# A change to a kernel

A Trainium2 kernel in raw Bass. Each change is traced through the code before it is run; then its result is given, and at the end why.

## The inputs

From the reference program:

~~~python
kernel_name = 'mk_xattn_ffn_d4_seqx_r8_7ae67a'
~~~

The reference program's inputs, by name, type and shape:

~~~text
x: float32 [8, 256, 128]
ctx_1024: float32 [8, 256, 128]
fside_BxSxS2_0: float32 [8, 256, 256]
mask_BxSxS2_bk0: bool [8, 256, 256]
mask_Bx1xSxS2_ik1: int32 [8, 1, 256, 256]
mask_Bx1xSxS2_if1: int32 [8, 1, 256, 256]
L0_xattn_position_bias: float32 [16, 256, 256]
L0_xattn_Wq: float32 [1024, 128]
L0_xattn_Wk: float32 [1024, 128]
L0_xattn_Wv: float32 [1024, 128]
L0_xattn_Wo: float32 [128, 1024]
L0_ffn_keys: float32 [16, 128]
L0_ffn_w1: float32 [16, 512, 128]
L0_ffn_b1: float32 [16, 512]
L0_ffn_w2: float32 [16, 128, 512]
L0_ffn_b2: float32 [16, 128]
L0_ffn_rw: float32 [16, 128]
L0_ffn_rb: float32 [16]
L1_xattn_Wq: float32 [128, 128]
L1_xattn_bq: float32 [128]
L1_xattn_Wk: float32 [128, 128]
L1_xattn_bk: float32 [128]
L1_xattn_Wv: float32 [128, 128]
L1_xattn_bv: float32 [128]
L1_xattn_Wo: float32 [128, 128]
L1_xattn_bo: float32 [128]
L1_ffn_gate_w: float32 [8, 128]
L1_ffn_lb_bias: float32 [8]
L1_ffn_expert_gate_w: float32 [8, 64, 128]
L1_ffn_expert_up_w: float32 [8, 64, 128]
L1_ffn_expert_down_w: float32 [8, 128, 64]
L1_ffn_shared_gate_w: float32 [128, 128]
L1_ffn_shared_up_w: float32 [128, 128]
L1_ffn_shared_down_w: float32 [128, 128]
L2_ffn_gate_w: float32 [16, 128]
L2_ffn_w1: float32 [16, 64, 128]
L2_ffn_w2: float32 [16, 128, 64]
L2_ffn_sfc1: float32 [256, 128]
L2_ffn_sfc2: float32 [256, 128]
L2_ffn_sfc3: float32 [128, 256]
L3_xattn_Wq: float32 [128, 128]
L3_xattn_bq: float32 [128]
L3_xattn_Wk: float32 [128, 128]
L3_xattn_bk: float32 [128]
L3_xattn_Wv: float32 [128, 128]
L3_xattn_bv: float32 [128]
L3_xattn_Wo: float32 [128, 128]
L3_xattn_bo: float32 [128]
L3_ffn_fast_b: float32 [16, 16]
L3_ffn_w_fc: float32 [512, 128]
L3_ffn_w_proj: float32 [128, 512]
L3_ffn_u: float32 [512, 16]
L3_ffn_v: float32 [16, 128]
L3_ffn_gate: float32 []
~~~

## The kernel

This version passes the check below. Parts that the changes do not touch are left out, as marked.

~~~python
from collections import namedtuple
from contextlib import ExitStack
from itertools import product
import numpy as np
import concourse.bass as bass
from concourse import mybir
F32 = mybir.dt.float32
F16 = mybir.dt.float16
BF16 = mybir.dt.bfloat16
I32 = mybir.dt.int32
U32 = mybir.dt.uint32
U8 = mybir.dt.uint8
# ... lines 13 to 15 left out
P = 128
B = 8
S = 256
SB = S // P
D = 128
TILES = B * SB
CHUNK = 512
CT = CHUNK // P
CHUNKS = B * S // CHUNK
# ... lines 25 to 30 left out
E0, F0 = 16, 512
E1, I1 = 8, 64
E2, I2 = 16, 64
EMAX = 16
# ... lines 35 to 43 left out
    scale = base[None, :] ** (pos / 512.0)[:, None]
# ... lines 45 to 74 left out
        self.eng, self.sem, self.base, self.n = eng, sem, 0, 0
    def step(self, ins):
        ins.then_inc(self.sem, 1)
        self.n += 1
        return self
    def settle(self):
        self.eng.wait_ge(self.sem, self.base + self.n)
    def turn(self, i, per, first=0):
# ... lines 83 to 87 left out
def wait(eng, sem, value):
    if isinstance(value, int) and value <= 0:
        return
    eng.wait_ge(sem, value)
# ... lines 92 to 94 left out
def build(nc, io, out, upto=99):
    ctx = ExitStack()
    with ctx:
        def sem(name):
            return ctx.enter_context(nc.semaphore(name))
        psum = ctx.enter_context(nc.psum_tensor("bank", [P, 8 * 512], F32))
        bank = [psum[:, k * 512:(k + 1) * 512] for k in range(8)]
        width = 53100
        sbuf = ctx.enter_context(nc.sbuf_tensor("sbuf", [P, width], F32))
        top = [0]
        def take(shape, dt=F32):
            n = int(np.prod(shape))
            words = -(-n * mybir.dt.size(dt) // 32) * 8
            assert top[0] + words <= width, (top[0], words)
            flat = sbuf[:, top[0]:top[0] + words]
            top[0] += words
            flat = (flat if dt == F32 else flat.bitcast(dt))[:, 0:n]
            if len(shape) == 2:
                flat = flat.rearrange("p (a b) -> p a b", b=shape[1])
            if len(shape) == 3:
                flat = flat.rearrange("p (a b c) -> p a b c", b=shape[1], c=shape[2])
            return flat
        x = take([TILES, D])
        xn_t = take([B * S])
# ... lines 119 to 132 left out
        near = {name: take(shape) for name, shape in (("keys_t", [EMAX]), ("rw_t", [EMAX]), ("rb", [EMAX]), ("b2", [D]), ("at", [EMAX]))}
        g0, g0b, key2 = (take([EMAX]) for _ in range(3))
        phases = top[0]
        top[0] = 36800
        far = {}
        for name, shape in (
# ... lines 139 to 144 left out
            ("w_fc", [4, D]), ("w_proj", [F0]), ("u_t", [F0]), ("v", [D]), ("fast_b", [16]), ("gate", [1]),
            ("causal", [P // 2]), ("own", [HG]), ("block", [P]), ("turn", [4 * SB * D]),
        ):
            far[name] = take(shape)
# ... lines 149 to 161 stand in the diff
        x_steps = [0]
        programs = {"sync": [], "gpsimd": [], "scalar": [], "vector": [], "tensor": []}
        dve_chain = sem("dve_chain")
        chains = {}
        def dve(eng):
            if "v" not in chains:
                chains["v"] = Chain(eng, dve_chain)
            return chains["v"]
        def load_x(sp, k):
            tiles = slice(CT * k, CT * k + CT)
            sp.dma_start(x[:, tiles, :], io["x"][:, tiles, :]).then_inc(x_in[k], 16)
        def broadcast(name, rows):
            src = io[name]
            return src.partition_broadcast(P) if len(src.shape) == 1 else src.to_broadcast([P] + list(src.shape[1:]))
# ... lines 176 to 182 stand in the diff
                sp.dma_start(tile[0:src.shape[0]], src).then_inc(far_in, 16)
        nrm_dve = sem("nrm_stats")
        nrm_rstd = sem("nrm_rstd")
# ... lines 186 to 192 stand in the diff
        g_ready = sem("g_ready")
        g_turned = sem("g_turned")
# ... lines 195 to 197 left out
        top[0] = phases
# ... lines 199 to 216 left out
        body = top[0]
        class Norm:
# ... lines 219 to 224 left out
            def ready(self, k):
                return self.tbase + k + 1
# ... lines 227 to 238 left out
            def power(self, g, a, b):
                at = slice(SB * a, SB * b)
                g.wait_ge(nrm_dve, self.base + b)
                g.tensor_tensor(rstd[:, at], var[:, at], half[:, at], ALU.pow).then_inc(nrm_rstd, b - a)
            def scale(self, v, a, b, factor=None):
# ... lines 244 to 273 left out
        class Gate:
# ... lines 275 to 286 left out
            def logits(self, pe, h, to):
                a, z = self.parts[h]
                E = self.E
# ... lines 290 to 372 left out
            def totals(self, v):
                E = self.E
# ... lines 375 to 378 left out
            def total(self, pe, to):
                E = self.E
# ... lines 381 to 383 left out
            def mean(self, v, src):
                c = dve(v)
                E = self.E
# ... lines 387 to 394 left out
                last.then_inc(g_turned, 1)
            def turned(self, eng, k):
# ... lines 397 to 404 stand in the diff
                "projected",
                "evacuated",
# ... lines 407 to 427 left out
            HW = 2 * S
            JOBS, QK = 5, 4
# ... lines 430 to 440 left out
            if masked:
                raw_m = take([2, HW], I32)
                raw_b = take([2, HW])
                low = take([HW])
# ... lines 445 to 449 left out
            high = take([2, HW], F16)
# ... lines 451 to 479 left out
            def pool(g):
                def split_(b, k):
                    g.wait_ge(s["evacuated"], b * JOBS + k + 1)
                    n = k % 2
                    pair, kind = divmod(k, 2)
                    g.tensor_tensor(high[:, n, :], x32[:, n, :], split[:, kind:kind + 1].to_broadcast([P, HW]), ALU.mult)                     .then_inc(s["cast"], 1)
                    g.wait_ge(s["cast"], b * QK + k + 1)
                    if k == 0:
                        wait(g, s["weighed"], PER_BATCH * (b - 1))
                    g.tensor_tensor((qs, ks)[kind][b % 2][:, 2 * pair:2 * pair + 2, :],
                                    x32[:, n, :].rearrange("p (a b) -> p a b", b=S),
                                    high[:, n, :].rearrange("p (a b) -> p a b", b=S), ALU.add).then_inc(s["halved"], 1)
                for b in range(B):
                    for k in range(QK):
                        split_(b, k)
                    if gated and b == 1:
# ... lines 496 to 505 stand in the diff
                        lead.halves(g, b)
            def tensor(pe):
                pe.wait_ge(far_in, 16 * FAR_LOADS)
                def project(b, k):
                    if b == 0:
                        wait(pe, s["evacuated"], k - 1)
                    elif k == 0 and b >= 3:
                        pe.wait_ge(x_done, x0 + b - 2)
                    else:
                        pe.wait_ge(s["evacuated"], b * JOBS + k)
                    if k == 0:
                        pe.wait_ge(ctx_in[b % 2], b // 2 * 16 + 16)
                        pe.wait_ge(nrm_xt, nm.ready(b or late[0][0] - 1))
# ... lines 519 to 532 left out
                def scores(u):
# ... lines 534 to 537 left out
                    for m in range(SB):
                        for c, rows in enumerate(rows_of(n)):
                            last = pe.matmul(bank[S_BANK[c]][:, m * S:(m + 1) * S], qs[b % 2][rows, n // 2, m * P:(m + 1) * P],
                                             ks[b % 2][rows, n // 2, :], start=m == 0, stop=m == 1 and not masked,
                                             skip_group_check=True)
                    if masked:
                        if n == 0:
                            pe.wait_ge(s["masks"], 2 * b + 1)
                        for c in range(2):
                            last = pe.matmul(bank[S_BANK[c]][:, :], eye16, add_q[b % 2], start=False, stop=True,
                                             skip_group_check=True)
# ... lines 549 to 556 left out
                def weigh(u):
# ... lines 558 to 561 left out
                    for c, rows in enumerate(rows_of(n)):
                        sh = shift[rows, (u // 2) % 2, :].unsqueeze(1).to_broadcast([32, SB, S])
                        pe.matmul(bank[W_BANK[c]][:, :], drop[rows, HG + rows.start // 32, :], sh, start=True, stop=False,
                                  skip_group_check=True)
# ... lines 566 to 690 left out
                v.tensor_scalar(bqs, bq, DH ** -0.5, None, ALU.mult).then_inc(s["ready"], 1)
# ... lines 692 to 717 left out
                    v.tensor_scalar(part_of[:, :, :, 0], rm, FLOOR, None, ALU.max).then_inc(s["cut"], 1)
# ... lines 719 to 787 left out
        def wide_attention(nm, after, lead):
# ... lines 789 to 815 left out
            HW = 2 * S
            VS = DH0 + 2
            JOBS, QK, NP, AHEAD, BEHIND = 12, 8, PAIRS, 3, 2
# ... lines 819 to 929 left out
            def pool(g):
                g.wait_ge(eyes_ready, 1)
                nm.power(g, 0, 2)
                for k in range(GROUPS):
                    g.dma_start(bias_q[:, HG * k:HG * k + HG, :], io["bias0_q"][:, HG * k:HG * k + HG, :])\
                     .then_inc(biasq_in[k], 16)
                for p in range(2):
                    for k in range(2):
                        rest = val[p][:, :, k, :].rearrange("p t (h c) -> p t h c", c=VS)
                        for at in range(DH0, VS):
                            last = g.memset(rest[:, :, :, at:at + 1], 1.0 if k == 0 and at == DH0 else 0.0)
                    last.then_inc(s["vready"], 1)
                for k in range(1, CHUNKS):
                    nm.power(g, 2 * k, 2 * k + 2)
                def split_(b, k):
                    g.wait_ge(s["evacuated"], b * JOBS + k + 1)
                    to, _ = part_tiles(b, k)
                    g.tensor_tensor(to[1], like(x32[:, k % 2, :], to[1]), to[0], ALU.subtract).then_inc(s["halved"], 1)
                def low(u):
                    g.wait_ge(s["exps"], u + 1)
                    for c in range(2):
                        cols = slice(c * HW, (c + 1) * HW)
                        g.tensor_tensor(p_low[:, u % PROBS, cols], exps[:, u % 2, cols], p_high[:, u % PROBS, cols],
                                        ALU.subtract).then_inc(s["probs"], 1)
                for k in range(JOBS):
                    split_(0, k)
                for u in range(UNITS):
                    b, n = divmod(u, NP)
                    jobs = JOBS_AT[n] if b + 1 < B else ()
                    for k in jobs[:1]:
                        split_(b + 1, k)
                    if b and n == TURN_AT - 1:
                        after.power(g, b - 1, b)
                    low(u)
                    for k in jobs[1:]:
                        split_(b + 1, k)
                    if b == B - 1 and n < CHUNKS - 1:
                        if n == 0:
                            g.wait_ge(s["projected"], B * JOBS)
                        lead.halves(g, n)
# ... lines 970 to 1128 left out
            def scalar(act):
# ... lines 1130 to 1132 left out
                def project(b, k):
# ... lines 1134 to 1140 left out
                    scale = DH0 ** -0.5 if k < QK and k % 2 == 0 else 1.0
                    to, src = part_tiles(b, k)
# ... lines 1143 to 1154 left out
                def turn_out(T):
# ... lines 1156 to 1158 left out
                    act.activation(att_t[:, 2 * k:2 * k + 2, :], bank[TR][:, :].rearrange("p (n c) -> p n c", c=S),
                                   ACT.Copy).then_inc(s["att_t"], 1)
# ... lines 1161 to 1186 left out
            def vector(v):
# ... lines 1188 to 1194 left out
                nm.scale(v, 0, 2)
                for k in range(1, CHUNKS):
                    v.wait_ge(x_in[k], 16)
                    nm.stats(v, 2 * k, 2 * k + 2)
# ... lines 1199 to 1205 stand in the diff
                    v.wait_ge(mask_in[b % 2], b // 2 * 32 + 32)
                    if k == 1:
# ... lines 1208 to 1210 left out
                def scores(u):
# ... lines 1212 to 1214 left out
                    for j, m in product(range(2), range(SB)):
                        cols = slice(m * S, (m + 1) * S)
# ... lines 1217 to 1224 left out
                    v.tensor_scalar(part_of[:, :, :, 0], rm, FLOOR, None, ALU.max).then_inc(s["cut"], 1)
# ... lines 1226 to 1250 left out
                def out(b, m):
                    v.wait_ge(s["outed"], SB * b + m + 1)
                    xs = x[:, SB * b + m, :]
# ... lines 1254 to 1260 stand in the diff
                v.tensor_tensor(g0b, bank[TR][:, 0:E0], near["rb"], ALU.add)
                for u in range(AHEAD):
# ... lines 1263 to 1265 left out
                for u in range(UNITS):
# ... lines 1267 to 1278 left out
                    if b and n == TURN_AT - 2:
                        v.wait_ge(x_done, x0 + SB * b)
# ... lines 1281 to 1292 left out
                v.wait_ge(x_done, x0 + SB * B)
# ... lines 1294 to 1301 left out
        def experts0(nm, after, ahead):
# ... lines 1303 to 1324 left out
            LAG = 4
            BUFS = 8
            LOW_AHEAD, ADDED_AHEAD = 4, 2
            SCALE = 2.0 ** 8
# ... lines 1329 to 1334 left out
            x16 = take([2, B * S], F16)
# ... lines 1336 to 1345 left out
            hid = take([4, CHUNK])
            hid16 = [take([BUFS, CHUNK], F16) for _ in range(2)]
            assert top[0] <= 36800
            PASSES = ((0, 0), (0, 1), (1, 0))
# ... lines 1350 to 1354 left out
            def halves(g, k):
                c = slice(k * CHUNK, (k + 1) * CHUNK)
                if k == 0:
                    g.sem_inc(s["low"], LOW_AHEAD)
                g.wait_ge(nrm_xt, nm.ready(2 * k + 1))
                g.tensor_copy(x16[:, 0, c], xn_t[:, c]).then_inc(s["x16"], 1)
                g.wait_ge(s["x16"], 2 * k + 1)
                g.tensor_tensor(x16[:, 1, c], xn_t[:, c], x16[:, 0, c], ALU.subtract).then_inc(s["x16"], 1)
# ... lines 1363 to 1470 left out
            def pool(g):
                def low(i, u):
                    g.wait_ge(s["hidden"], i * TU + u + 1)
                    g.tensor_tensor(hid16[1][:, u % BUFS, :], hid[:, u % 4, :], hid16[0][:, u % BUFS, :], ALU.subtract)\
                     .then_inc(s["low"], 1)
                for u in range(TU):
                    if u == 5:
                        nm.power(g, B - 1, B)
                    if u == 9:
                        halves(g, CHUNKS - 1)
                    low(0, u)
                with g.Fori(1, PAIRS0 - 1) as i:
                    for u in range(TU):
                        low(i, u)
                for u in range(TU):
                    if u in (25, 29):
                        k = (u - 25) // 4
                        after.power(g, 2 * k, 2 * k + 2)
                    low(PAIRS0 - 1, u)
                for k in range(2, CHUNKS):
                    after.power(g, 2 * k, 2 * k + 2)
# ... lines 1492 to 1630 left out
        def routed_feed_forward(layer, nm, after, ahead):
# ... lines 1632 to 1641 left out
            E, NT = E1, 5
# ... lines 1643 to 1663 left out
            SPREADS, DOWNS, LOGITS, TOTALS, TURNED = (4, 5), (6, 7), 5, 7, 7
# ... lines 1665 to 1681 left out
            def halves(g, k):
                cols = slice(k * S, (k + 1) * S)
                g.wait_ge(nrm_xt, nm.ready(k))
                g.tensor_copy(x16[:, 0, cols], xn_t[:, cols]).then_inc(s["x16"], 1)
                g.wait_ge(s["x16"], 2 * k + 1)
                g.tensor_tensor(x16[:, 1, cols], xn_t[:, cols], x16[:, 0, cols], ALU.subtract).then_inc(s["x16"], 1)
# ... lines 1688 to 1747 left out
            def scalar(act):
                nm.copy(act, B - 1, B, bank[TURNED])
                gate.exps(act, 1)
                for k in range(CHUNKS):
                    gate.turned(act, k)
                    src = bank[SPREADS[k % 2]][0:E, :]
                    cols = slice(k * CHUNK, (k + 1) * CHUNK)
# ... lines 1755 to 1759 left out
            def vector(v):
                c = dve(v)
                def hidden(m):
# ... lines 1763 to 1772 left out
                def add(k):
                    v.wait_ge(s["down"], (k + 1) * NT)
                    xs = x[:, k * CT:(k + 1) * CT, :]
                    v.tensor_tensor(xs, bank[DOWNS[k % 2]][:, :].rearrange("p (t d) -> p t d", d=D), xs, ALU.add)\
                     .then_inc(x_done, 1)
                    v.wait_ge(x_done, x0 + k + 1)
                    after.stats(v, 2 * k, 2 * k + 2)
# ... lines 1780 to 1806 left out
            def pool(g):
                ahead["zeros"](g)
                for k in range(CHUNKS):
                    for b in (2 * k, 2 * k + 1):
                        ahead["keys"](g, b)
                    after.power(g, 2 * k, 2 * k + 2)
            def append_programs():
# ... lines 1814 to 1820 left out
        def gated_feed_forward(nm, after, ahead, tail):
            s = {k: sem("f2_" + k) for k in (
                "inner",
                "acted",
                "hidden",
                "down",
# ... lines 1827 to 1840 stand in the diff
            wg, wu, wd, spread = far["wg2"], far["wu2"], far["wd2"], far["expert"]
            top[0] = 29888
            x16 = take([2, B * S], F16)
# ... lines 1844 to 1858 stand in the diff
                g.wait_ge(s["w16"], 1)
# ... lines 1860 to 1862 left out
                g.wait_ge(s["w16"], 3)
# ... lines 1864 to 1870 stand in the diff
                    g.tensor_copy(to[:, 0, :], flat).then_inc(s["w16"], 1)
# ... lines 1872 to 1878 stand in the diff
                g.tensor_copy(x16[:, 0, cols], xn_t[:, cols]).then_inc(s["x16"], 1)
                g.wait_ge(s["x16"], 2 * k + 1)
                g.tensor_tensor(x16[:, 1, cols], xn_t[:, cols], x16[:, 0, cols], ALU.subtract).then_inc(s["x16"], 1)
            def turn_bank(k):
                return bank[(SPREADS if k < 2 else UPS)[k % 2]]
            def at_unit(c, t):
                return c * NT + tiles.index(t)
            def tensor(pe):
                def inner(m):
                    c, t = units[m]
                    if m % NT == 0:
                        pe.wait_ge(s["x16"], 4 * c + 4)
                    if m == 0:
                        pe.wait_ge(s["w16"], WEIGHTS)
                    if m >= 2:
                        pe.wait_ge(s["hidden"], m - 1)
                    if t == 0:
                        gate.ready(pe, c)
                    if t >= routed and c >= 2:
                        gate.ready(pe, 3)
                        pe.wait_ge(nrm_xt, after.ready(2 * c - 3))
                    cols = slice(c * CHUNK, (c + 1) * CHUNK)
# ... lines 1901 to 1903 left out
                    if t >= routed:
                        at = t - routed
                        for k, (w, xk) in enumerate(PASSES):
                            last = pe.matmul(bank[UPS[m % 2]][:, :], wu16[:, w, at * P:(at + 1) * P], x16[:, xk, cols],
                                             start=k == 0, stop=k == 2)
                    else:
                        last = pe.matmul(bank[SPREADS[m % 2]][:, :], spread16[0:ROWS, t * P:(t + 1) * P],
                                         gates16[0:ROWS, cols], start=True, stop=True)
# ... lines 1912 to 1926 stand in the diff
                        pe.wait_ge(nrm_xt, nm.ready(B - 2))
                        for k in range(2):
                            gate.turn(pe, k, turn_bank(k))
                    if m < len(units):
                        inner(m)
# ... lines 1932 to 1950 left out
            def scalar(act):
                def high(k):
                    gate.turned(act, k)
                    act.activation(gates16[HIGH, k * CHUNK:(k + 1) * CHUNK], turn_bank(k)[0:E, :], ACT.Copy)\
# ... lines 1955 to 1965 stand in the diff
                        gate.exps(act, 1)
                    if m == at_unit(1, 2):
                        for k in (2, 3):
                            high(k)
# ... lines 1970 to 1975 stand in the diff
                    cols = slice(k * CHUNK, (k + 1) * CHUNK)
                    v.wait_ge(s["gated"], k + 1)
                    v.tensor_tensor(gates16[LOW, cols], turn_bank(k)[0:E, :], gates16[HIGH, cols], ALU.subtract)\
                     .then_inc(g_t, 1)
# ... lines 1980 to 1987 stand in the diff
                        last = v.tensor_tensor(h, a, bank[SPREADS[m % 2]][:, :], ALU.mult)
                    last.then_inc(s["hidden"], 1)
# ... lines 1990 to 1997 stand in the diff
                    low(k)
                for m in range(len(units)):
                    hidden(m)
                    if m == at_unit(0, 4):
# ... lines 2002 to 2007 left out
                    if m == at_unit(0, 7):
                        gate.choose(v, 1)
                    if m == at_unit(1, 3):
                        for k in (2, 3):
# ... lines 2012 to 2018 stand in the diff
                        ahead["first"](v)
                    tail["vector"](v, m, bank[UPS[0]], bank[UPS[1]])
# ... lines 2021 to 2028 stand in the diff
            def append_programs():
                assert x_steps[0] == x0
                x_steps[0] += CHUNKS
                programs["sync"].append(sync)
                programs["tensor"].append(tensor)
                programs["scalar"].append(scalar)
# ... lines 2035 to 2050 stand in the diff
            scale = take([8])
            low = take([F0])
            fast = take([F0])
# ... lines 2054 to 2061 stand in the diff
                if step == 0:
                    pe.matmul(to[0:16, :], far["fast_b"][0:16, :], far["u_t"][0:16, :], start=True, stop=True)\
                      .then_inc(s["made_pe"], 1)
                if step == 1:
                    pe.wait_ge(s["made"], 1)
                    pe.matmul(to[:, :], far["v"][0:16, :], low[0:16, :], start=True, stop=True).then_inc(s["made_pe"], 1)
                if step == 2:
                    pe.wait_ge(s["made"], 3)
                    for t in range(4):
                        last = pe.transpose(to[:, t * P:(t + 1) * P], fc_e[:, t, :], eye)
                    last.then_inc(s["made_pe"], 1)
                if step == 3:
                    pe.wait_ge(s["made"], 5)
                    for t in range(4):
                        last = pe.transpose(to[:, t * P:(t + 1) * P], proj_e[:, t * P:(t + 1) * P], eye)
                    last.then_inc(s["made_pe"], 1)
            def ternary(v, n, step):
                c = dve(v)
                w, to, shape = ((far["w_fc"], fc_e, 4), (far["w_proj"], proj_e, 1))[n]
# ... lines 2081 to 2094 left out
                if step == 3:
                    c.step(v.tensor_scalar(t3, t3, -1.0, 1.0, ALU.max, ALU.min)).settle()
                    c.step(v.tensor_scalar(t3, t3, ROUND, ROUND, ALU.add, ALU.subtract))
                if step == 4:
                    c.step(v.tensor_tensor(t3, t3, w3, ALU.subtract))
                if step == 5:
                    c.step(v.tensor_tensor(t3, w3, t3, ALU.add))
# ... lines 2102 to 2107 stand in the diff
                if m == 7:
                    v.wait_ge(s["made_pe"], 2)
                    v.tensor_copy(fast, first[:, :]).then_inc(s["made"], 1)
                if 16 <= m <= 22:
# ... lines 2112 to 2118 stand in the diff
                if 27 <= m <= 33:
# ... lines 2120 to 2147 stand in the diff
                        inner(m)
                    if m >= LAG:
                        down(m - LAG)
                    if m == TURN_AT:
                        pe.wait_ge(nrm_xt, nm.ready(B - 2))
                        nm.turn(pe, B - 1, B, bank[TURNED])
# ... lines 2154 to 2177 stand in the diff
                    sp.dma_start(out[:, k * CT:(k + 1) * CT, :], x[:, k * CT:(k + 1) * CT, :]).then_inc(s["stored"], 16)
                sp.wait_ge(s["stored"], 16 * CHUNKS)
            def append_programs():
# ... lines 2181 to 2191 stand in the diff
                "keys",
                "ready",
# ... lines 2194 to 2200 left out
                "kept",
                "output",
# ... lines 2203 to 2209 stand in the diff
            C = P // 2
            top[0] = 18752
            tok = take([TILES, D])
            key = take([TILES, D])
            query = [take([SB, D]) for _ in range(2)]
# ... lines 2215 to 2238 left out
            def sync(sp):
                wait(sp, x_done, x0 - CHUNKS)
# ... lines 2241 to 2244 left out
            def zeros(g):
                g.wait_ge(x_done, x0 - CHUNKS)
# ... lines 2247 to 2255 left out
            def tensor(pe):
# ... lines 2257 to 2284 left out
                def mix(b, k):
# ... lines 2286 to 2290 left out
                    for t, j in product(range(SB), range(HG)):
                        for half, g in product(range(2), range(2 * k, 2 * k + 2)):
                            rows = slice(C * half, C * half + C)
                            at = j * GROUPS * 32 + 32 * g
                            last = pe.matmul(out_at(half)[32 * g:32 * g + 32, t * C:(t + 1) * C],
                                             val[b % 2][rows, t, at:at + 32], p[rows, HG * (g % 2) + j, t, :],
                                             start=t == j == 0, stop=j == HG - 1 and t == half == 0,
                                             skip_group_check=True)
# ... lines 2299 to 2371 left out
            def vector(v):
                c = dve(v)
                def mask(b, k):
# ... lines 2375 to 2377 left out
                    v.tensor_tensor(prob[(2 * b + k) % 4].rearrange("p h t c -> p (h t) c"),
                                    psum[:, 1024 * k:1024 * k + 1024].rearrange("p (n c) -> p n c", c=C),
                                    far["causal"].unsqueeze(1).to_broadcast([P, n, C]), ALU.mult)                     .then_inc(s["masked"], 1)
                def state(b):
                    v.wait_ge(s["state"], b + 1)
                    wait(v, s["output"], b - 1)
                    v.tensor_tensor(kept[b % 2], bank[5][:, 0:3 * P].rearrange("p (k d) -> p k d", d=P),
                                    far["block"].unsqueeze(1).to_broadcast([P, 3, P]), ALU.mult).then_inc(s["kept"], 1)
                def add(b):
                    v.wait_ge(s["back"], b + 1)
                    xs = x[:, b * SB:(b + 1) * SB, :]
                    v.tensor_tensor(xs, bank[6][:, S:2 * S].rearrange("p (t d) -> p t d", d=D), xs, ALU.add)                     .then_inc(x_done, 1)
                for b in range(B):
# ... lines 2391 to 2397 left out
                    if b:
                        v.wait_ge(x_done, x0 + b)
# ... lines 2400 to 2407 left out
                v.wait_ge(x_done, x0 + B)
# ... lines 2409 to 2413 left out
            def pool(g):
                g.wait_ge(x_done, x0)
                lead.weights(g)
                for b in range(B):
                    after.power(g, b, b + 1)
                    if b >= 2:
                        lead.halves(g, b - 2)
                for b in (B - 2, B - 1):
                    lead.halves(g, b)
            def rotate_first(v, k):
                if k in (1, 2):
                    rotate(v, k - 1)
            ahead["zeros"], ahead["keys"], ahead["rotate"] = zeros, keys, rotate_first
            programs["sync"].append(sync)
            programs["gpsimd"].append(pool)
            programs["tensor"].append(tensor)
            programs["scalar"].append(scalar)
            programs["vector"].append(vector)
        def sublayers():
            first, second, third = Norm(), Norm(), Norm()
            ahead = {}
# ... lines 2435 to 2446 left out
            sixth, seventh, eighth = Norm(), Norm(), Norm()
            ahead3 = {}
            tail = {}
            lead = gated_feed_forward(sixth, seventh, ahead3, tail)
            retention(fifth, beside, sixth, lead)
            yield
# ... lines 2453 to 2461 stand in the diff
                break
        block = ctx.enter_context(nc.Block())
        @block.sync
        def _(sp):
# ... lines 2466 to 2468 left out
        def _(g):
# ... lines 2470 to 2472 left out
        def _(act):
# ... lines 2474 to 2476 left out
        def _(v):
# ... lines 2478 to 2480 left out
        def _(pe):
# ... lines 2482 to 2542 left out
def kernel(**inputs):
# ... lines 2544 to 2547 left out
    io = {n: nc.dram_tensor(n, a.shape, mybir.dt.from_np(a.dtype), kind="ExternalInput").ap()
# ... lines 2549 to 2553 left out
~~~

## The check

Each version is built for the chip and then run in the instruction-level simulator with its race detector on. The run must end, and the outputs must be finite and agree with the reference within bounds. A version can fail by a data race, a semaphore race, a deadlock, NaN or inf, wrong values, a read of memory that it has not written, or a refusal by the build. The simulator fills memory that was never written with NaN and refuses most reads of bytes that still belong to an earlier tile. The race detector takes semaphore waits and drains, with what follows from them, as order. Queue order serves between TensorE's matmuls and transposes, except in the row-tile case below; on another engine it does not order a compute instruction's write after an earlier compute instruction's read, whatever the distance. It also counts as data races, when nothing orders them, two engines on one PSUM bank and 32-partition quadrant, reads included; two matmuls from different row tiles of one tiling mode into one bank and quadrant; and two Pool instructions in which different Q7 cores both read or both write the same 16 partitions, the cores being counted from each operand's start partition. A wait on an engine's compute instruction covers its earlier compute instructions. Most reads of SBUF or PSUM bytes last written under another tensor's name are refused, padding included.

## Change 1, to the kernel above

~~~diff
--- before.py
+++ after.py
@@ -149,13 +149,11 @@
         x_in = [sem(f"x_in{k}") for k in range(CHUNKS)]
         eye_in = sem("eye_in")
         const_in = sem("const_in")
-        near_in = sem("near_in")
         far_in = sem("far_in")
         w0_in = [sem(f"w0_in{k}") for k in range(4)]
         biast_in = [sem(f"biast_in{g}") for g in range(GROUPS)]
         biasq_in = [sem(f"biasq_in{g}") for g in range(GROUPS)]
         eyes_ready = sem("eyes_ready")
-        sp_step = sem("sp_step")
         far_loads = [0]
         FAR_LOADS = len(far)
         x_done = sem("x_done")
@@ -176,7 +174,7 @@
         def near_sync(sp):
             for name, tile in near.items():
                 src = broadcast(name, P) if name == "rb" else io[name]
-                sp.dma_start(tile[0:src.shape[0]], src).then_inc(near_in, 16)
+                sp.dma_start(tile[0:src.shape[0]], src).then_inc(const_in, 16)
         def far_sync(sp, some):
             for name, tile in some:
                 src = broadcast(name, P) if name == "lb1" else io[name]
@@ -186,7 +184,6 @@
         nrm_xn = sem("nrm_xn")
         nrm_turned = sem("nrm_turned")
         nrm_xt = sem("nrm_xt")
-        g_const = sem("g_const")
         g_psum = sem("g_psum")
         g_val = sem("g_val")
         g_exp = sem("g_exp")
@@ -397,8 +394,8 @@
                 eng.wait_ge(g_turned, self.base["turned"] + k + 1)
             def ready(self, eng, k):
                 eng.wait_ge(g_t, self.base["turned"] + k + 1)
-        def narrow_attention(layer, nm, late, ahead, after, lead=None):
-            gated = lead is not None
+        def narrow_attention(layer, nm, late, ahead, after, lead):
+            gated = layer == 1
             masked = layer == 1
             L = f"n{layer}_"
             s = {k: sem(L + k) for k in (
@@ -496,10 +493,9 @@
                         lead.weights(g)
                     if b >= 2:
                         after.power(g, b - 2, b - 1)
-                    if gated and b >= 3:
+                    if b >= 3:
                         lead.halves(g, b - 3)
-                if gated:
-                    lead.halves(g, B - 3)
+                lead.halves(g, B - 3)
                 for b in (B - 2, B - 1):
                     after.power(g, b, b + 1)
                     if gated:
@@ -1199,7 +1195,7 @@
                     if k >= 2:
                         nm.scale(v, 2 * k - 2, 2 * k)
                 nm.scale(v, B - 2, B)
-                v.wait_ge(const_in, 32)
+                v.wait_ge(const_in, 16 * (2 + len(near)))
                 v.tensor_copy(drop, drop_col.unsqueeze(2).to_broadcast([P, 2 * HG, P])).then_inc(eyes_ready, 1)
                 v.tensor_copy(eye16, eye).then_inc(eyes_ready, 1)
                 def masks(b, k):
@@ -1254,7 +1250,6 @@
                     v.tensor_tensor(xs, pr_bank("out", b, m)[:, 0:P], xs, ALU.add).then_inc(x_done, 1)
                 for k in range(2):
                     masks(0, k)
-                v.wait_ge(near_in, 16 * len(near))
                 v.scalar_tensor_tensor(g0, near["keys_t"], 2.0, near["rw_t"], ALU.mult, ALU.add)
                 v.scalar_tensor_tensor(key2, near["keys_t"], -1.0, near["keys_t"], ALU.mult, ALU.mult).then_inc(s["keys"], 1)
                 v.wait_ge(s["keys"], 2)
@@ -1827,14 +1822,16 @@
                 "x16",
                 "w16",
                 "gated",
+                "high",
+                "low",
             )}
             x0 = x_steps[0] + B
             E, NT = E2, 10
             routed = E // 2
             shared = NT - routed
             SCALE = 2.0 ** 8
-            LAG = 2
-            RING, HIDS = 4, 6
+            LAG = 4
+            RING, HIDS = 4, 8
             gate = Gate(2, nm)
             tiles = list(range(routed, NT)) + list(range(routed))
             units = [(c, t) for c in range(CHUNKS) for t in tiles]
@@ -1844,15 +1841,17 @@
             wg16, wu16 = take([2, NT * P], F16), take([2, shared * P], F16)
             spread16 = take([routed * P], F16)
             gates16 = take([B * S], F16)
-            assert top[0] <= 35072
+            wd16 = take([2, NT * D], F16)
+            assert top[0] <= 36800
             top[0] = body
             acted = take([RING, CHUNK])
-            hid = take([HIDS, CHUNK])
-            assert top[0] <= 17728
+            hid = take([RING, CHUNK])
+            hid16 = [take([HIDS, CHUNK], F16) for _ in range(2)]
+            assert top[0] <= 20800
             HIGH, LOW, ROWS = slice(0, E), slice(32, 32 + E), 64
             PASSES = ((0, 0), (0, 1), (1, 0))
             INNER, UPS, SPREADS, DOWNS, EARLY = (0, 1), (2, 3), (4, 5), (6, 7), 7
-            TURN_AT = 7
+            TURN_AT = 9
             def weights(g):
                 flat = spread[0:E].rearrange("p t c -> p (t c)")
                 g.memset(gates16[0:ROWS], 0.0).then_inc(s["w16"], 1)
@@ -1864,7 +1863,7 @@
                 g.tensor_copy(spread16[LOW], flat).then_inc(s["w16"], 1)
                 g.wait_ge(s["w16"], 4)
                 at = 4
-                for w, to, n in ((wg, wg16, NT), (wu, wu16, shared)):
+                for w, to, n in ((wg, wg16, NT), (wu, wu16, shared), (wd, wd16, NT)):
                     flat = w.rearrange("p t c -> p (t c)")
                     g.tensor_tensor(flat, flat, scale_col[:, 0:1].to_broadcast([P, n * P]), ALU.mult).then_inc(s["w16"], 1)
                     g.wait_ge(s["w16"], at + 1)
@@ -1872,7 +1871,7 @@
                     g.wait_ge(s["w16"], at + 2)
                     g.tensor_tensor(to[:, 1, :], flat, to[:, 0, :], ALU.subtract).then_inc(s["w16"], 1)
                     at += 3
-            WEIGHTS = 10
+            WEIGHTS = 13
             def halves(g, k):
                 cols = slice(k * S, (k + 1) * S)
                 g.wait_ge(nrm_xt, nm.ready(k))
@@ -1912,15 +1911,17 @@
                     last.then_inc(s["inner"], 1)
                 def down(m):
                     c, t = units[m]
-                    pe.wait_ge(s["hidden"], m + 1)
+                    pe.wait_ge(s["low"], m + 1)
                     first, last_ = t == tiles[0], t == tiles[-1]
                     if first:
                         pe.wait_ge(x_done, x0 + max(c - 1, 0))
                     if first and c == 1:
                         gate.read(pe, 1)
                     for j in range(CT):
-                        last = pe.matmul(bank[DOWNS[c % 2]][:, j * P:(j + 1) * P], hid[:, m % HIDS, j * P:(j + 1) * P],
-                                         wd[:, t, :], start=first and j == 0, stop=last_, skip_group_check=True)
+                        for k, (h, w) in enumerate(PASSES):
+                            last = pe.matmul(bank[DOWNS[c % 2]][:, j * P:(j + 1) * P],
+                                             hid16[h][:, m % HIDS, j * P:(j + 1) * P], wd16[:, w, t * D:(t + 1) * D],
+                                             start=first and j == k == 0, stop=last_ and k == 2, skip_group_check=True)
                     last.then_inc(s["down"], 1)
                 for m in range(len(units) + LAG):
                     if m == 2:
@@ -1955,11 +1956,17 @@
                        .then_inc(s["gated"], 1)
                 for k in range(2):
                     high(k)
+                def high_hidden(m):
+                    act.wait_ge(s["hidden"], m + 1)
+                    wait(act, s["down"], m - HIDS + 1)
+                    act.activation(hid16[0][:, m % HIDS, :], hid[:, m % RING, :], ACT.Copy).then_inc(s["high"], 1)
                 for m in range(len(units)):
                     act.wait_ge(s["inner"], m + 1)
                     wait(act, s["hidden"], m - RING + 1)
                     act.activation(acted[:, m % RING, :], bank[INNER[m % 2]][:, :], ACT.Silu, scale=1 / SCALE)\
                        .then_inc(s["acted"], 1)
+                    if m:
+                        high_hidden(m - 1)
                     if m == at_unit(0, 3):
                         nm.copy(act, B - 1, B, bank[EARLY])
                     if m == at_unit(0, 6):
@@ -1970,6 +1977,7 @@
                     if m >= NT and m % NT == TURN_AT:
                         c = m // NT - 1
                         after.copy(act, 2 * c, 2 * c + 2, bank[UPS[0]])
+                high_hidden(len(units) - 1)
             def vector(v):
                 c = dve(v)
                 def low(k):
@@ -1980,8 +1988,8 @@
                 def hidden(m):
                     _, t = units[m]
                     v.wait_ge(s["acted"], m + 1)
-                    wait(v, s["down"], m - HIDS + 1)
-                    a, h = acted[:, m % RING, :], hid[:, m % HIDS, :]
+                    wait(v, s["low"], m - RING + 1)
+                    a, h = acted[:, m % RING, :], hid[:, m % RING, :]
                     if t >= routed:
                         last = v.scalar_tensor_tensor(h, bank[UPS[m % 2]][:, :], 1 / SCALE, a, ALU.mult, ALU.mult)
                     else:
@@ -1990,8 +1998,8 @@
                 def add(k):
                     v.wait_ge(s["down"], (k + 1) * NT)
                     xs = x[:, k * CT:(k + 1) * CT, :]
-                    v.tensor_tensor(xs, bank[DOWNS[k % 2]][:, :].rearrange("p (t d) -> p t d", d=D), xs, ALU.add)\
-                     .then_inc(x_done, 1)
+                    v.scalar_tensor_tensor(xs, bank[DOWNS[k % 2]][:, :].rearrange("p (t d) -> p t d", d=D), 1 / SCALE, xs,
+                                           ALU.mult, ALU.add).then_inc(x_done, 1)
                     v.wait_ge(x_done, x0 + k + 1)
                     after.stats(v, 2 * k, 2 * k + 2)
                 for k in range(2):
@@ -2012,7 +2020,7 @@
                             low(k)
                     if m >= NT and m % NT == LAG + 1:
                         add(m // NT - 1)
-                    if m >= NT and m % NT == LAG + 2:
+                    if m >= NT and m % NT == LAG + 3:
                         k = m // NT - 1
                         after.scale(v, 2 * k, 2 * k + 2)
                     if m == at_unit(2, 6):
@@ -2021,8 +2029,14 @@
                 add(CHUNKS - 1)
                 after.scale(v, B - 2, B)
             def pool(g):
-                for k in range(CHUNKS):
-                    after.power(g, 2 * k, 2 * k + 2)
+                for m in range(len(units)):
+                    g.wait_ge(s["high"], m + 1)
+                    g.tensor_tensor(hid16[1][:, m % HIDS, :], hid[:, m % RING, :], hid16[0][:, m % HIDS, :], ALU.subtract)\
+                     .then_inc(s["low"], 1)
+                    if m >= NT and m % NT == LAG + 1:
+                        k = m // NT - 1
+                        after.power(g, 2 * k, 2 * k + 2)
+                after.power(g, B - 2, B)
             def sync(sp):
                 sp.wait_ge(x_done, x0)
                 ahead["sync"](sp)
@@ -2035,16 +2049,20 @@
                 programs["vector"].append(vector)
                 programs["gpsimd"].append(pool)
             return FeedLead(gate, weights, halves, append_programs)
+        EndLead = namedtuple("EndLead", "halves programs")
         def last_feed_forward(nm, tail):
-            s = {k: sem("f3_" + k) for k in ("inner", "acted", "hidden", "down", "made", "made_pe", "stored")}
+            s = {k: sem("f3_" + k) for k in ("inner", "acted", "hidden", "high", "low", "down", "x16", "made", "made_pe", "stored")}
             x0 = x_steps[0] + B
-            NT, LAG, RING = 4, 2, 4
+            NT, LAG, RING, HIDS = 4, 4, 4, 8
+            SCALE = 2.0 ** 8
+            PASSES = ((0, 0), (0, 1), (1, 0))
             units = [(c, t) for c in range(CHUNKS) for t in range(NT)]
-            top[0] = 35072
-            fc_t = take([F0])
-            proj_t = take([4, D])
-            assert top[0] <= 36800
-            top[0] = 17728
+            top[0] = 28864
+            fc16 = take([2, F0], F16)
+            proj16 = take([2, F0], F16)
+            assert top[0] <= 29888
+            x16 = take([2, B * S], F16)
+            top[0] = 20800
             fc_e = take([4, D])
             proj_e = take([F0])
             tern = take([F0])
@@ -2054,8 +2072,9 @@
             assert top[0] <= 24832
             top[0] = 24832
             acted = take([RING, CHUNK])
+            top[0] = body
             hid = take([RING, CHUNK])
-            assert top[0] <= 29888
+            hid16 = [take([HIDS, CHUNK], F16) for _ in range(2)]
             INNER, DOWNS, TURNED = (0, 1), (6, 7), 2
             TURN_AT = 6
             def make(pe, step, to):
@@ -2102,6 +2121,7 @@
                 if step == 6:
                     v.tensor_tensor(to3, t3, sc.unsqueeze(2).to_broadcast(wide), ALU.mult).then_inc(s["made"], 1)
             def make_vector(v, m, first, second):
+                c = dve(v)
                 if m == 3:
                     v.wait_ge(s["made_pe"], 1)
                     v.tensor_copy(low[0:16, :], first[0:16, :]).then_inc(s["made"], 1)
@@ -2112,7 +2132,9 @@
                     ternary(v, 0, m - 16)
                 if m == 26:
                     v.wait_ge(s["made_pe"], 3)
-                    v.scalar_tensor_tensor(fc_t, fast, far["gate"][:, 0:1], second[:, :], ALU.mult, ALU.add)\
+                    c.step(v.scalar_tensor_tensor(fast, fast, far["gate"][:, 0:1], second[:, :], ALU.mult, ALU.add)).settle()
+                    c.step(v.tensor_scalar(fc16[:, 0, :], fast, SCALE, None, ALU.mult)).settle()
+                    v.scalar_tensor_tensor(fc16[:, 1, :], fast, SCALE, fc16[:, 0, :], ALU.mult, ALU.subtract)\
                      .then_inc(s["made"], 1)
                 if m == 27:
                     v.wait_ge(s["made"], 4)
@@ -2120,28 +2142,40 @@
                     ternary(v, 1, m - 27)
                 if m == 37:
                     v.wait_ge(s["made_pe"], 4)
-                    v.tensor_copy(proj_t, second[:, :].rearrange("p (t d) -> p t d", d=D)).then_inc(s["made"], 1)
+                    c.step(v.tensor_scalar(proj16[:, 0, :], second[:, :], SCALE, None, ALU.mult)).settle()
+                    v.scalar_tensor_tensor(proj16[:, 1, :], second[:, :], SCALE, proj16[:, 0, :], ALU.mult, ALU.subtract)\
+                     .then_inc(s["made"], 1)
+            def halves(g, k):
+                cols = slice(k * S, (k + 1) * S)
+                g.wait_ge(nrm_xt, nm.ready(k))
+                g.tensor_copy(x16[:, 0, cols], xn_t[:, cols]).then_inc(s["x16"], 1)
+                g.wait_ge(s["x16"], 2 * k + 1)
+                g.tensor_tensor(x16[:, 1, cols], xn_t[:, cols], x16[:, 0, cols], ALU.subtract).then_inc(s["x16"], 1)
             def tensor(pe):
                 def inner(m):
                     c, t = units[m]
                     if m == 0:
                         pe.wait_ge(s["made"], 6)
                     if t == 0:
-                        pe.wait_ge(nrm_xt, nm.ready(2 * c + 1))
+                        pe.wait_ge(s["x16"], 4 * c + 4)
                     if m >= 2:
                         pe.wait_ge(s["hidden"], m - 1)
-                    pe.matmul(bank[INNER[m % 2]][:, :], fc_t[:, t * P:(t + 1) * P], xn_t[:, c * CHUNK:(c + 1) * CHUNK],
-                              start=True, stop=True).then_inc(s["inner"], 1)
+                    for k, (w, xk) in enumerate(PASSES):
+                        last = pe.matmul(bank[INNER[m % 2]][:, :], fc16[:, w, t * P:(t + 1) * P],
+                                         x16[:, xk, c * CHUNK:(c + 1) * CHUNK], start=k == 0, stop=k == 2)
+                    last.then_inc(s["inner"], 1)
                 def down(m):
                     c, t = units[m]
-                    pe.wait_ge(s["hidden"], m + 1)
+                    pe.wait_ge(s["low"], m + 1)
                     if t == 0:
                         pe.wait_ge(x_done, x0 + max(c - 1, 0))
                     if t == 0 and c == 1:
                         pe.wait_ge(nrm_xt, nm.ready(B - 2))
                     for j in range(CT):
-                        last = pe.matmul(bank[DOWNS[c % 2]][:, j * P:(j + 1) * P], hid[:, m % RING, j * P:(j + 1) * P],
-                                         proj_t[:, t, :], start=t == 0 and j == 0, stop=t == NT - 1, skip_group_check=True)
+                        for k, (h, w) in enumerate(PASSES):
+                            last = pe.matmul(bank[DOWNS[c % 2]][:, j * P:(j + 1) * P],
+                                             hid16[h][:, m % HIDS, j * P:(j + 1) * P], proj16[:, w, t * D:(t + 1) * D],
+                                             start=t == j == k == 0, stop=t == NT - 1 and k == 2, skip_group_check=True)
                     last.then_inc(s["down"], 1)
                 for m in range(len(units) + LAG):
                     if m < len(units):
@@ -2154,24 +2188,38 @@
             def scalar(act):
                 for m in range(len(units)):
                     act.wait_ge(s["inner"], m + 1)
-                    wait(act, s["hidden"], m - RING + 1)
-                    act.activation(acted[:, m % RING, :], bank[INNER[m % 2]][:, :], ACT.Relu).then_inc(s["acted"], 1)
+                    wait(act, s["low"], m - RING + 1)
+                    act.activation(acted[:, m % RING, :], bank[INNER[m % 2]][:, :], ACT.Relu, scale=1 / SCALE)\
+                       .then_inc(s["acted"], 1)
+                    act.wait_ge(s["acted"], m + 1)
+                    wait(act, s["down"], m - HIDS + 1)
+                    act.activation(hid16[0][:, m % HIDS, :], acted[:, m % RING, :], ACT.Square).then_inc(s["high"], 1)
                     if m == TURN_AT:
                         nm.copy(act, B - 1, B, bank[TURNED])
             def vector(v):
                 def add(k):
                     v.wait_ge(s["down"], (k + 1) * NT)
                     xs = x[:, k * CT:(k + 1) * CT, :]
-                    v.tensor_tensor(xs, bank[DOWNS[k % 2]][:, :].rearrange("p (t d) -> p t d", d=D), xs, ALU.add)\
-                     .then_inc(x_done, 1)
+                    v.scalar_tensor_tensor(xs, bank[DOWNS[k % 2]][:, :].rearrange("p (t d) -> p t d", d=D), 1 / SCALE, xs,
+                                           ALU.mult, ALU.add).then_inc(x_done, 1)
                 for m in range(len(units)):
                     v.wait_ge(s["acted"], m + 1)
-                    wait(v, s["down"], m - RING + 1)
-                    a = acted[:, m % RING, :]
-                    v.tensor_tensor(hid[:, m % RING, :], a, a, ALU.mult).then_inc(s["hidden"], 1)
-                    if m >= NT and m % NT == LAG:
-                        add(m // NT - 1)
-                add(CHUNKS - 1)
+                    wait(v, s["low"], m - RING + 1)
+                    v.scalar_tensor_tensor(hid[:, m % RING, :], bank[INNER[m % 2]][:, :], 1 / SCALE, acted[:, m % RING, :],
+                                           ALU.mult, ALU.mult).then_inc(s["hidden"], 1)
+                    if m >= 2 * NT and m % NT == LAG % NT + 1:
+                        add(m // NT - 2)
+                for k in range(CHUNKS - 2, CHUNKS):
+                    add(k)
+            def pool(g):
+                for m in range(len(units)):
+                    if m == TURN_AT + 1:
+                        for k in (B - 2, B - 1):
+                            halves(g, k)
+                    g.wait_ge(s["hidden"], m + 1)
+                    g.wait_ge(s["high"], m + 1)
+                    g.tensor_tensor(hid16[1][:, m % HIDS, :], hid[:, m % RING, :], hid16[0][:, m % HIDS, :], ALU.subtract)\
+                     .then_inc(s["low"], 1)
             def sync(sp):
                 for k in range(CHUNKS):
                     sp.wait_ge(x_done, x0 + k + 1)
@@ -2181,11 +2229,12 @@
                 assert x_steps[0] == x0
                 x_steps[0] += CHUNKS
                 programs["sync"].append(sync)
+                programs["gpsimd"].append(pool)
                 programs["tensor"].append(tensor)
                 programs["scalar"].append(scalar)
                 programs["vector"].append(vector)
             tail["tensor"], tail["vector"] = make, make_vector
-            return append_programs
+            return EndLead(halves, append_programs)
         def retention(nm, ahead, after, lead):
             s = {k: sem("r_" + k) for k in (
                 "rotated",
@@ -2203,7 +2252,7 @@
                 "gathered",
                 "back",
             )}
-            LOADS = 4
+            LOADS = 2
             c_in = [sem(f"r_c_in{k}") for k in range(LOADS)]
             x0 = x_steps[0]
             x_steps[0] += B
@@ -2453,9 +2502,9 @@
             lead.programs()
             yield
             end = last_feed_forward(eighth, tail)
-            narrow_attention(3, seventh, late=((6, 8, 4),), ahead=ahead3, after=eighth)
+            narrow_attention(3, seventh, late=((6, 8, 4),), ahead=ahead3, after=eighth, lead=end)
             yield
-            end()
+            end.programs()
             yield
         for n, _ in enumerate(sublayers()):
             if n + 1 == upto:
~~~

### Trace

1. The hunks, in order.
 - `near_in`, `sp_step` and `g_const` go. The near loads increment `const_in`.
 - `narrow_attention` always takes a lead. `gated` becomes `layer == 1`, and `halves` runs for every layer.
 - The wide attention's vector wait becomes `16 * (2 + len(near))`, and the later near wait goes.
 - Gated FFN: semaphores `high`, `low`; LAG 4, HIDS 8; new `wd16`, `hid16`; WEIGHTS 13, TURN_AT 9; three-pass down; act `high_hidden`; pool subtraction; scaled add; scale at LAG+3.
 - Last FFN: `fc16`, `proj16`, `x16`, `hid16`, moved buffers, pool program, `EndLead`.
 - `make_vector` writes f16 pairs.
 - Retention: LOADS 4 to 2.
 - The end of the program passes `lead=end` and calls `end.programs()`.

2. Semaphore count. Removed: 3 names and 2 `r_c_in`, so 5. Added: `high`, `low` in f2 and `high`, `low`, `x16` in f3, so 5. The Trainium skill's overview gives 256 semaphores per core; the total does not grow. The use of LOADS is in left-out lines.

3. `const_in`. `near` has five entries, so the wait is 16*7 = 112, all seven full increments if two constant loads precede. Could a partial sum satisfy it? 112 is the whole total of those loads, so every one has landed. This wait precedes `g0`'s read of `near["keys_t"]` on the same engine, so the removed wait is covered. It also now precedes the two `eyes_ready` increments printed after it. Whether sync issues `near_sync` without first needing `eyes_ready`, and whether another wait on `const_in` at 16 or 32 exists, is in left-out lines. That stays a small risk.

4. Space for the gated FFN, in words. From 29888: x16 2048 gives 31936; wg16 1280 gives 33216; wu16 256 gives 33472; spread16 512 gives 33984; gates16 1024 gives 35008; wd16 1280 gives 36288, within 36800. From `body`: acted 2048, hid 2048, hid16 2 x 2048, total 8192. The old total was 2048+3072 = 5120 under 17728, so body <= 12608 and the new top is <= 20800. The assert holds.

5. Overlaps. `hid16` can reach 18752..20800, which is retention's `tok`. Is `tok` dead? The first act write follows `hidden` 1, which the vector queue issues after retention's `v.wait_ge(x_done, x0 + B)`. The eighth add follows `back`, hence the mixing that needed the tokens. `fc_e, proj_e, tern, scale, low, fast` now take 5*512+8 = 2568 from 20800, ending at 23368 <= 24832 and clear of hid16. `fc16` and `proj16` take 512 words each from 28864, exactly 29888. They live through attention 3, whose layout is left out.

6. Weights. For `wd`, `w16` rises by three: at = 4, 7, 10, ending at 13 = WEIGHTS. PE's m == 0 wait of 13 orders all of `wd16` before any down. `n * P` equals NT*D since D = P. The scale is undone by `1 / SCALE` in `add`.

7. Gated ring by hand.
 - m=0: act writes acted[0]; vector writes hid[0]; at act trip 1 `high_hidden(0)` waits hidden 1; pool waits high 1 and writes hid16[1][0]; PE trip 4 waits low 1.
 - m=4: vector overwrites hid[0] after low 1. That pool instruction waited high 1, so both readers are finished.
 - m=8: act overwrites hid16[0][0] after `down` 1. Pool's overwrite follows high 9, which inherits that.
 - m=39: the high comes from the trailing `high_hidden(39)`, its low follows, and PE trip 43 runs down(39).

 acted[m%4] is guarded by hidden m-3. An inner bank is reused after hidden m-1, and that vector instruction had waited for act's read.

8. Can the new chain close a cycle? Vector at m waits low m-3; that needs high m-3, issued on act trip m-3, needing inner m-2. PE inner(m) needs only hidden m-1. PE down(m-4) needs low m-3, at high(m-4). All point backward.
 - m=15: vector `add(0)` waits down 10, from PE trip 13. It runs after hidden(15), and PE trip 13 needs nothing later than hidden 12 and low 10.
 - Pool does low(15), which needs act trip 16 (hidden 16, inner 17); inner(16) needs hidden 15. Then pool powers 0..1, whose stats follow add(0).
 - m=17: vector `scale` gets that power.
 - m=19: the turn into bank 2, copied by act at 19. inner(20) takes bank 2 only after `after.ready(1)`. Units 12..19 use SPREADS, so bank 2 is free of inner writes.

 The same holds at 25/27/29 and 35/37/39. Pool's final `power(g, B - 2, B)` meets add(3). down(20), in bank 6, waits x_done x0+1. down(10), in bank 7, now runs at trip 14 behind `gate.read(pe, 1)`; the gate's choose is at vector trip 9.

9. PSUM grouping. Down starts only with `first and j == k == 0`. The Trainium skill's PSUM page says first_mm clears the whole bank's bits and later matmuls overwrite where they are clear. Column blocks j = 1..3 therefore overwrite on their first pass and then add. No second start occurs within the chunk.

10. `make_vector`. made: m=3 gives 1, m=7 gives 2, ternary 0 gives 3, m=26 gives 4, ternary 1 gives 5, m=37 gives 6. At 26, `fast` is rewritten in place, settled, read into fc16[0], settled, and read again. The Trainium skill's vector page warns that same-engine read-after-write needs a semaphore; `.settle()` supplies it. The copy of `fast` at 7 is covered through made 3, PE and made_pe 3. At 37, proj16[0] is settled before its read. Each instruction at 37 has one PSUM input and SBUF f16 output, so it is legal. Bank 3 is next written by unit 31 after the read at 26. The read at 37 follows made_pe 4.

11. Last FFN halves. The narrow pool gives halves 0..4 for b=3..7, then 5. The pool program at m=7 gives 6 and 7. x16 then counts 12 and 16. inner(0) needs 4, inner(4) needs 8, inner(8) needs 12, inner(12) needs 16. Half 7 needs tile batch 7's copy, on act trip 6, from PE's turn at trip 6, which first needs down(2) and low 3. Pool is already at 7, so no cycle forms. A halves wait at batch b is on b-3, whose power was at b-1, the same order as layer 1. `EndLead` has no `weights`, and `if gated and b == 1` excludes layer 3.

12. Last ring. Act writes acted after low m-3, squares into hid16[0] after acted m+1 and down m-7. Vector writes hid after low m-3. Pool waits both hidden and high. Vector reads the INNER bank only after acted m+1, so act has left it; PE refills after that hidden. Adds fall at m=9 (down 4) and m=13 (down 8), then 2 and 3 at the end. down(8) at PE trip 12 needs add(0), down(12) at trip 16 needs add(1); both are earlier. Both paths compute relu squared, so the low half is a small true residue.

13. hid and hid16 in the last FFN start at `body`, on attention 3's buffers, ending at <= 18752. Can an attention reader still be running? Act's first write follows inner 1, which covers all earlier PE work. That work consumed the outputs of the split and softmax stages. Vector is in queue order after its attention program and also waits acted 1. Readers in left-out lines cannot be listed, but the printed stages all feed PE.

14. Weighing. No printed line gives a certain fault. The riskiest new access is act's overwrite of `hid16[0]` in slot m % 8, closed by `wait(act, s["down"], m - HIDS + 1)`. Pool's matching write is closed through `high`. Remaining doubt lies in left-out placement: attention 3 against 28864..29888, `near_sync` order, and LOADS. The forecast is that the version passes.

Verdict before the run: it passes the check (chance of passing: 79 in 100).

### Result

The version deadlocked.

~~~text
DeadlockException: Deadlock detected!
simulate(): machine quiescent with 18 timeline(s) still parked — deadlock:
  core 0 I-1348: parked on SemWait { wait: SyncWait { sync_type: semaphore, id: 126, ant_name: Some("nrm_xt"), wait_mode: sem_ge_imm, wait_value: Some(40), wait_reg: None }, receive_overhead_ns: 35 }
  core 0 I-17964: parked on SemWait { wait: SyncWait { sync_type: semaphore, id: 211, ant_name: Some("f2_low"), wait_mode: sem_ge_imm, wait_value: Some(1), wait_reg: None }, receive_overhead_ns: 12 }
  core 0 I-284: parked on SemWait { wait: SyncWait { sync_type: semaphore, id: 238, ant_name: Some("n3_projected"), wait_mode: sem_ge_imm, wait_value: Some(5), wait_reg: None }, receive_overhead_ns: 0 }
[cut]
~~~

## Trying a fix

Three parked lines are printed and the rest is cut: `nrm_xt` at 40, `f2_low` at 1, `n3_projected` at 5. The 40 is likely `ready(B - 1)` of the sixth norm. Retention's pool ends with `lead.halves(g, B - 1)`, which waits for that copy. ACT makes it in the gated program at `at_unit(0, 3)`, trip 5, after the new `high_hidden(4)`. That needs hidden 5; vector's `hidden(4)` needs low 1; low 1 comes from the next pool program, which halves 7 holds back. PE's `down(0)` needs low 1 too. Step 8 left out this earlier pool program. The new `low` waits set the cycle off. Half 7 must come after the first lows. Moving only ACT's copy would leave PE's left-out turn possibly behind `down(0)`. The last program already defers its half 7.

~~~diff
--- before.py
+++ after.py
@@ -2031,4 +2031,6 @@
             def pool(g):
                 for m in range(len(units)):
+                    if m == at_unit(0, 3) + 1:
+                        halves(g, B - 1)
                     g.wait_ge(s["high"], m + 1)
                     g.tensor_tensor(hid16[1][:, m % HIDS, :], hid[:, m % RING, :], hid16[0][:, m % HIDS, :], ALU.subtract)\
@@ -2468,6 +2470,5 @@
                     if b >= 2:
                         lead.halves(g, b - 2)
-                for b in (B - 2, B - 1):
-                    lead.halves(g, b)
+                lead.halves(g, B - 2)
             def rotate_first(v, k):
                 if k in (1, 2):
~~~

Pool reaches half 7 at m = 6, after `low(5)`. That needed high 6, which ACT issues on trip 6 behind the copy, so the half's wait is already met. Lows 0 and 1 free PE and vector for the turn and its copy. The `x16` total stays 16, first needed by `inner(30)`, and half 6 stays earlier. No space or semaphore changes. The remaining risk is a second fault, hidden until now, in attention 3 or the last program, whose placement rests on left-out lines. Chance of passing: 77 in 100.

The patched version passed the check.

The run confirms that no deadlock or second fault remains in the simulator; the patched version was not run on a chip. The patch cures the cycle and keeps the three-pass change. It gives up computing half 7 before the gated FFN's first six lows. A somewhat later Pool trip would serve too, provided half 7 still comes before `low(29)`: the high that `low(29)` waits for is issued on ACT's trip 30, behind `inner(30)`, which needs the half. The turn's place rests on left-out lines, as the try's "possibly" allows. So does the number 40, since the lines that set `tbase` are not printed. That half 7 was the wait that closed the cycle is borne out by the patch, which moves only that half.

## Why change 1 failed

The deciding rule comes from the code: each engine runs its appended programs in order, so a wait at the end of one program holds back every increment of the next. Before the change, `down` waited on `hidden`, and the gated FFN's Pool had no part in the ring, so the late half was harmless. A chip would hang as well, since these are real semaphore waits.

The trace in hindsight. Step 8 went wrong: "PE inner(m) needs only hidden m-1. ... All point backward." It left out that in PE's queue `inner(m)` also stands behind `down(m-5)`, and it started Pool at low 1 without asking what precedes it on Pool's queue. Step 7 assumed the same with "pool waits high 1 and writes hid16[1][0]".

Step 11 made the needed check for the last FFN, where half 7 sits inside the Pool loop at m = 7, but no step made it for the gated FFN. The patched version gives the gated FFN the same arrangement.

Step 14's "No printed line gives a certain fault" is therefore false, and its doubts about left-out placement looked in the wrong place.

To carry over. When a change puts an engine into a ring it was not part of before, take the waits that stand on that engine's queue before its first instruction in the ring, the last waits of its preceding program among them, and check that their producers do not need an increment that the engine makes only behind those waits.
